# A change to a kernel

A Trainium2 kernel in raw Bass. Each change is traced through the code before it is run; then its result is given, and at the end why.

## The inputs

The reference program's inputs, by name, type and shape:

~~~text
x: float32 [32, 64, 1024]
cond_128: float32 [32, 128]
L0_cond_W0: float32 [128, 128]
L0_cond_b0: float32 [128]
L0_cond_W1: float32 [128, 128]
L0_cond_b1: float32 [128]
L0_cond_W2: float32 [128, 8]
L0_cond_b2: float32 [8]
L0_cond_weight: float32 [8, 64, 64, 1]
L0_cond_bias_k: float32 [8, 64]
L0_ffn_W_base: float32 [1024, 1024]
L0_ffn_gate_W: float32 [8, 1024]
L0_ffn_A: float32 [8, 8, 1024]
L0_ffn_B: float32 [8, 1024, 8]
~~~

## The kernel

This version passes the check below. Parts that the changes do not touch are left out, as marked.

~~~python
import concourse.bass as bass
from concourse import mybir
from contextlib import ExitStack
F32 = mybir.dt.float32
F32R = mybir.dt.float32r
U32 = mybir.dt.uint32
I32 = mybir.dt.int32
ACT = mybir.ActivationFunctionType
ALU = mybir.AluOpType
AX = mybir.AxisListType
P = 128
BATCH, CH, D = 32, 64, 1024
TOK = BATCH * CH
TILES = TOK // P
PAIRS = TILES // 2
KC = D // P
K = 8
E, R = 8, 8
ER = E * R
SCALING = 2.0
HID = 128
GZ = E + ER
OG = P // K // 2
NG = CH // OG
REP = P // K
AGG_BANK = 2
GS = 160
WB = 366
HK = 4
TS = 256
ROW_HI, ROW_LO = 64, 96
NAT = 3
G = 3
WIDTH = [364, 366, 366]
FIRST = [0, 364, 730]
NCOL = GZ + D
assert sum(WIDTH) == NCOL
SKIP = [GZ, 0, 0]
OUT0 = [0, WIDTH[0] - GZ, WIDTH[0] - GZ + WIDTH[1]]
OUTN = [WIDTH[0] - GZ, WIDTH[1], WIDTH[2]]
C_EMB, C_W0, C_W1, C_W2 = 0, 32, 160, 288
C_B0, C_B1, C_B2 = 296, 297, 298
C_MLP = 306
C_BK = 306
C_WL = C_BK + P
C_ALL = C_WL + NG * P
PC = 2
PIECES = G * KC // PC
PER_G = KC // PC
def build(nc, x, xt, wext, wn, bt, small, out):
    x_t = x.rearrange("b c h -> (b c) h").rearrange("(t p) h -> t p h", p=P)
    out_t = out.rearrange("b c h -> (b c) h").rearrange("(t p) h -> t p h", p=P)
    with ExitStack() as ctx:
        def sb(name, shape, dt=F32):
            return ctx.enter_context(nc.sbuf_tensor(name, shape, dt))
        def ps(name):
            return ctx.enter_context(nc.psum_tensor(name, [P, 512], F32))
        def sem(name):
            return ctx.enter_context(nc.semaphore(name))
        def over(name, shape, at, dt=F32):
            return nc.alloc_sbuf_tensor_at(name, shape, dt, offset=at)
        def place():
            return (nc.sbuf_base + 31) // 32 * 32
        raw_at = place()
        w_raw = sb("w_raw", [P, KC * NCOL])
        x_nat = over("x_nat", [P, 2, D], raw_at)
        u2 = over("u2", [P, WB], raw_at + 8192)
# ... lines 68 to 71 left out
        c22 = over("c22", [P, WB], late_at + 4096)
        S_AT = {1: 5568, 2: 19328, 3: 9664, 4: 15232}
# ... lines 74 to 87 left out
        w_hi = sb("w_hi", [P, KC * NCOL], F32R)
        w_lo = sb("w_lo", [P, KC * NCOL], F32R)
# ... lines 90 to 108 left out
        z_lo = sb("z_lo", [P, NCOL], F32R)
# ... lines 110 to 149 left out
        o_ps = [ps(f"o_ps{g}") for g in range(G)]
# ... lines 151 to 153 left out
        par_loaded = sem("par_loaded")
        bt_loaded = sem("bt_loaded")
        x0_loaded = [sem("x0_loaded_first"), sem("x0_loaded_second")]
        x1_loaded = [sem("x1_loaded_first"), sem("x1_loaded_second")]
        xt_loaded = [sem("xt_loaded_even"), sem("xt_loaded_odd")]
        xn_loaded = [sem("xn_loaded_even"), sem("xn_loaded_odd")]
        w_loaded = [sem(f"w_loaded{n}") for n in range(PIECES)]
        out_stored = [sem("out_stored_even"), sem("out_stored_odd")]
        consts = sem("consts")
        ones_ready = sem("ones_ready")
        ones32_ready = sem("ones32_ready")
        zeros_ready = sem("zeros_ready")
        expert_ready = sem("expert_ready")
# ... lines 167 to 171 left out
        att_mm = sem("att_mm")
        diag_ready = sem("diag_ready")
        bias_mm = sem("bias_mm")
        bias_ready = sem("bias_ready")
        agg_mm = sem("agg_mm")
        agg_ready = sem("agg_ready")
        w0_hi_ready = sem("w0_hi_ready")
        w_hi_ready = sem("w_hi_ready")
        w_lo_ready = sem("w_lo_ready")
        g_part_ready = sem("g_part_ready")
        g_sum_mm = sem("g_sum_mm")
        g_sum_ready = sem("g_sum_ready")
        late_biased = sem("late_biased")
        bias_t_mm = sem("bias_t_mm")
# ... lines 186 to 191 left out
        t_lo_ready = sem("t_lo_ready")
        zz_done = sem("zz_done")
        p_done = sem("p_done")
        oo_done = sem("oo_done")
        ll_done = sem("ll_done")
        emptied = sem("emptied")
        zz_hi = sem("zz_hi")
        zz_lo = sem("zz_lo")
        u_done = sem("u_done")
        p1_copied = sem("p1_copied")
        s_added = sem("s_added")
        s_hi_ready = sem("s_hi_ready")
        s_lo_ready = sem("s_lo_ready")
# ... lines 205 to 227 left out
        x01_lo_ready = sem("x01_lo_ready")
        z_done = sem("z_done")
        z_hi_ready = sem("z_hi_ready")
        z_lo_ready = sem("z_lo_ready")
        blk_hi_ready = sem("blk_hi_ready")
        blk_lo_ready = sem("blk_lo_ready")
        o_done = sem("o_done")
# ... lines 235 to 240 left out
        GATE_STEPS = 13
        Z_FIRST = [(0, 0), (1, 0), (0, 1), (0, 2), (1, 1), (1, 2)]
        agg_banks = [o_ps[1], o_ps[2], t_ps, z_ps[2]]
        GG = 17
        NP, NU, NO, NS = 7, 5, 6, 4
        J0 = 2
        bank_z, bank_a, bank_b, bank_c = z_ps[0], z_ps[1], z_ps[2], s_ps
        bank_f0 = t_ps
        T_RAW = {1: 4, 2: 10, 3: 8, 4: 6}
        def w_cols(w, g, k):
            at = KC * FIRST[g] + k * WIDTH[g]
            return w[:, at:at + WIDTH[g]]
        def piece(w, n):
            g, q = n // PER_G, n % PER_G
            at = KC * FIRST[g] + q * PC * WIDTH[g]
            return w[:, at:at + PC * WIDTH[g]]
        def x_half(half):
            return slice(half * D // 2, (half + 1) * D // 2)
        def z_at(t, g):
            return o_ps[0] if isinstance(t, int) and (t, g) == (0, 0) else z_ps[g]
        def z_place(t, g):
            if isinstance(t, int) and (t, g) in Z_FIRST:
                return Z_FIRST.index((t, g)) + 1
            return G * t + g + 1
        def z_cols(z, g):
            return z[:, FIRST[g]:FIRST[g] + WIDTH[g]]
        block = ctx.enter_context(nc.Block())
        @block.sync
        def _(sp):
            def load_xt(t, parity):
                sp.dma_start(xt_raw[:, parity, :], xt[t]).then_inc(xt_loaded[parity], 16)
            def load_xn(t, parity):
                sp.dma_start(x_nat[:, parity, :], x_t[t]).then_inc(xn_loaded[parity], 16)
            sp.dma_start(par[:, 0:C_MLP], small[:, 0:C_MLP]).then_inc(mlp_loaded, 16)
            def load_x01(t, half):
                cols = x_half(half)
                sp.dma_start(xt_raw[:, t, cols], xt[t][:, cols]).then_inc((x0_loaded, x1_loaded)[t][half], 16)
            def load_w(n):
                sp.dma_start(piece(w_raw, n), piece(wext, n)).then_inc(w_loaded[n], 16)
            load_x01(0, 0)
            load_w(0)
            load_x01(1, 0)
            load_w(1)
            load_x01(0, 1)
            load_x01(1, 1)
            load_w(2)
            load_w(3)
# ... lines 288 to 290 left out
            for half in range(2):
                sp.dma_start(out_sb[half * ER:(half + 1) * ER, 0, :], bt).then_inc(bt_loaded, 16)
            sp.wait_ge(x01_lo_ready, 3)
            load_xt(2, 0)
            sp.wait_ge(w_lo_ready, PER_G)
            sp.wait_ge(g_part_ready, 1)
            load_xn(0, 0)
            load_xn(1, 1)
            def load_wn(n):
                sp.dma_start(w_nat[:, n % NAT, :], wn[n * P:(n + 1) * P, :]).then_inc(wn_loaded[n % NAT], 16)
            for n in range(NAT):
                load_wn(n)
            sp.wait_ge(x01_lo_ready, 4)
            load_xt(3, 1)
            for n in range(NAT, KC):
                sp.wait_ge(r_step, n - NAT + 1)
                load_wn(n)
            def load_rows(t):
                for row, src in ((ROW_HI, bias_t_hi), (ROW_HI + 1, bias_t_lo), (ROW_LO, bias_t_hi)):
                    sp.dma_start(lora_b[row:row + 1, t % 2, :].bitcast(F32),
                                 src[t:t + 1, :].bitcast(F32)).then_inc(row_loaded[t % 2], 16)
            def step(j, parity, keep=False):
                t = 2 * j + parity
                sp.wait_ge(evacuated, G * t)
                if not keep:
                    sp.dma_start(out_t[t - 1], out_sb[:, 1 - parity, :]).then_inc(out_stored[1 - parity], 16)
                load_xn(t + 1, 1 - parity)
                load_rows(t + 1)
# ... lines 319 to 330 left out
            def store(t, lo, hi):
                sp.dma_start(out_t[t][:, lo:hi], out_sb[:, t % 2, lo:hi]).then_inc(out_stored[t % 2], 16)
# ... lines 333 to 378 left out
            def diagonal(n):
                pool.wait_ge(r_step, n + 1)
                nc.gpsimd.tensor_scalar(r_diag[:, n, :], ident[:, :], r_col[:, n:n + 1], None,
                                        ALU.mult).then_inc(diag_step, 1)
# ... lines 383 to 389 left out
        def _(act):
            def x1_high(half):
                cols = x_half(half)
                act.wait_ge(x1_loaded[half], 16)
                nc.scalar.activation(xt_hi[:, 1, cols], xt_raw[:, 1, cols],
                                     ACT.Copy).then_inc((x1_hi_ready, x_hi_ready)[half], 1)
            def x_high(j, parity, first=False):
                t = 2 * j + parity
                act.wait_ge(xt_loaded[parity], j * 16)
                act.wait_ge(z_done, z_place(0, G - 1) if first else G * (t - 1))
                nc.scalar.activation(xt_hi[:, parity, :], xt_raw[:, parity, :], ACT.Copy).then_inc(x_hi_ready, 1)
            def w_high(n):
                act.wait_ge(w_loaded[n], 16)
                nc.scalar.activation(piece(w_hi, n), piece(w_raw, n), ACT.Copy).then_inc(w_hi_ready, 1)
            def z_high(t, g, first=False):
                act.wait_ge(z_done, z_place(t, g))
                if not first:
                    act.wait_ge(o_done, G * (t - 1) + g + 1)
                nc.scalar.activation(z_cols(z_hi, g), z_at(t, g)[:, 0:WIDTH[g]], ACT.Copy).then_inc(z_hi_ready, 1)
            def block_high(t, parity, first=False):
                if not first:
                    act.wait_ge(o_done, G * (t - 1))
                for s in range(2):
                    rows = slice(CH * s, CH * (s + 1))
                    nc.scalar.activation(blk_hi[rows, parity, rows],
                                         agg[rows, bass.ds(t, 1), :].rearrange("p t c -> p (t c)"),
                                         ACT.Copy).then_inc(blk_hi_ready, 1)
            def row_sum(n):
                act.wait_ge(wn_loaded[n % NAT], 16 * (n // NAT + 1))
                nc.scalar.activation(w_nat[:, n % NAT, :], w_nat[:, n % NAT, :], ACT.Copy,
                                     accum_out=r_col[:, n:n + 1]).then_inc(r_step, 1)
            def sum_copy(h):
                act.wait_ge(sum_mm, h + 1)
                act.wait_ge(main_done, 2 * G)
                cols = x_half(h)
                nc.scalar.activation(b_lo[ROW_LO:ROW_LO + 1, cols], s_ps[ROW_LO:ROW_LO + 1, :],
                                     ACT.Copy).then_inc(row_hi_ready, 1)
                nc.scalar.activation(b_lo[ROW_HI:ROW_HI + 2, cols], s_ps[ROW_HI:ROW_HI + 2, :],
                                     ACT.Copy).then_inc(row_hi_ready, 1)
                nc.scalar.activation(w_sum[:, cols], s_ps[:, :],
                                     ACT.Copy).then_inc(sum_ready, 1)
            def lora_copy(t):
                act.wait_ge(lora_t_mm, t + 1)
                nc.scalar.activation(lora_t[:, t % 2, :], t_ps[:, 0:P], ACT.Copy).then_inc(lora_t_ready, 1)
                nc.scalar.activation(lora_b[0:ER, t % 2, :], t_ps[0:ER, 0:P], ACT.Copy).then_inc(lora_t_ready, 1)
            def t_high(n, h):
                dst, src = (t_hi[n][:, h * 2 * WB:(h + 1) * 2 * WB], T_RAW[n]) if n != 3 else (piece(w_hi, 8 + h), 8)
                nc.scalar.activation(dst, piece(w_raw, src + h), ACT.Copy).then_inc(t_hi_ready, 1)
# ... lines 438 to 461 left out
            def ratio_exp(t):
                act.wait_ge(gate_step, GATE_STEPS * t + 3)
                nc.scalar.activation(ratio[:, 0:1], top[:, 0:1], ACT.Exp, bias=top[:, 1:2],
                                     scale=-1.0).then_inc(ratio_ready, 1)
# ... lines 466 to 519 left out
            step(1, 1)
            def zz_high(q, n, src, g):
                nc.scalar.activation(z_cols(z_hi, g), src, ACT.Copy).then_inc(zz_hi, 1)
            def ss_high(q, n):
                act.wait_ge(s_added, NS * q + n)
                nc.scalar.activation(s_hi[n][:, :], s_raw[n % 2 if n != 4 else 1][:, :], ACT.Copy).then_inc(s_hi_ready, 1)
            def xx_high(j, parity):
                act.wait_ge(xt_loaded[parity], j * 16)
                nc.scalar.activation(xt_hi[:, parity, :], xt_raw[:, parity, :], ACT.Copy).then_inc(xx_hi, 1)
            def bb_high(t, parity):
                for s in range(2):
                    rows = slice(CH * s, CH * (s + 1))
                    nc.scalar.activation(blk_hi[rows, parity, rows],
                                         agg[rows, bass.ds(t, 1), :].rearrange("p t c -> p (t c)"),
                                         ACT.Copy).then_inc(bb_hi, 1)
            def tt_copy(q, i):
                act.wait_ge(tt_mm, 2 * q + 2)
                cols = slice(P * i, P * (i + 1))
                nc.scalar.activation(lora_t[:, i, :], bank_z[:, cols], ACT.Copy).then_inc(tt_copied, 1)
                nc.scalar.activation(lora_b[0:ER, i, :], bank_z[0:ER, cols], ACT.Copy).then_inc(tt_copied, 1)
            def pair(j, first=False, last=False):
                q = j - J0
                if first:
                    z_high(2 * J0 - 1, 2)
                    lora_copy(2 * J0 - 1)
                    act.wait_ge(z_done, G * 2 * J0)
                    xx_high(j, 1)
                    t_high(3, 0)
                    t_high(3, 1)
                    act.wait_ge(t_lo_ready, 6)
                else:
                    act.wait_ge(u_done, NU * q)
                    zz_high(q - 1, 5, u2[:, :], 2)
                    act.wait_ge(p_done, NP * q)
                    xx_high(j, 1)
                ss_high(q, 1)
                if not first:
                    act.wait_ge(oo_done, NO * q - 2)
                    zz_high(q - 1, 6, c22[:, :], 2)
                ss_high(q, 2)
                act.wait_ge(zz_done, 2 * q + 1)
                if first:
                    act.wait_ge(o_done, G * (2 * J0 - 1) + 1)
                zz_high(q, 1, bank_z[:, 0:WIDTH[0]], 0)
                if first:
                    act.wait_ge(t_lo_ready, 8)
                ss_high(q, 3)
                if first:
                    act.wait_ge(o_done, G * 2 * J0)
                else:
                    act.wait_ge(oo_done, NO * q)
                bb_high(2 * j, 0)
                bb_high(2 * j + 1, 1)
                act.wait_ge(zz_done, 2 * q + 2)
                act.wait_ge(oo_done, NO * q + 1)
                zz_high(q, 2, bank_c[:, 0:WIDTH[0]], 0)
                ss_high(q, 4)
                act.wait_ge(p_done, NP * q + 1)
                if not first:
                    act.wait_ge(zz_lo, NO * q)
                nc.scalar.activation(u2[:, :], bank_a[:, 0:WB], ACT.Copy).then_inc(p1_copied, 1)
                act.wait_ge(gg_step, GG * q + 5)
                for i in range(2):
                    nc.scalar.activation(ratio2[:, i, :], top2[:, i, 0:1], ACT.Exp, bias=top2[:, i, 1:2],
                                         scale=-1.0).then_inc(gg_ratio, 1)
                if last:
                    act.wait_ge(u_done, NU * q + 3)
                    act.wait_ge(p_done, NP * q + 3)
                    nc.scalar.activation(zl_hi[:, :], c22[:, :], ACT.Copy).then_inc(last_hi, 1)
                act.wait_ge(p_done, NP * q + 5)
                if not last:
                    xx_high(j + 1, 0)
                zz_high(q, 3, bank_a[:, 0:WB], 1)
                tt_copy(q, 0)
                tt_copy(q, 1)
                act.wait_ge(u_done, NU * q + 4)
                act.wait_ge(oo_done, NO * q + 3)
                zz_high(q, 4, u3[:, :], 1)
            pair(J0, first=True)
            with act.Fori(J0 + 1, PAIRS - 1) as j:
                pair(j)
            pair(PAIRS - 1, last=True)
            q = PAIRS - 1 - J0
            act.wait_ge(u_done, NU * (q + 1))
            zz_high(q, 5, u2[:, :], 2)
        @block.vector
        def _(dve):
            def x_low(t, half):
                cols = x_half(half)
                nc.vector.tensor_tensor(xt_lo[:, t, cols], xt_raw[:, t, cols],
                                        xt_hi[:, t, cols].bitcast(F32), ALU.subtract).then_inc(x01_lo_ready, 1)
            def w_low(n):
                dve.wait_ge(w0_hi_ready if n == 0 else w_hi_ready, max(n, 1))
                nc.vector.tensor_tensor(piece(w_lo, n), piece(w_raw, n), piece(w_hi, n).bitcast(F32),
                                        ALU.subtract).then_inc(w_lo_ready, 1)
            def z_low(t, g):
                dve.wait_ge(z_hi_ready, G * t + g + 1)
                nc.vector.tensor_tensor(z_cols(z_lo, g), z_at(t, g)[:, 0:WIDTH[g]], z_cols(z_hi, g).bitcast(F32),
                                        ALU.subtract).then_inc(z_lo_ready, 1)
            def block_low(t, parity):
                dve.wait_ge(blk_hi_ready, 2 * t + 2)
                for s in range(2):
                    rows = slice(CH * s, CH * (s + 1))
                    nc.vector.tensor_tensor(blk_lo[rows, parity, rows],
                                            agg[rows, bass.ds(t, 1), :].rearrange("p t c -> p (t c)"),
                                            blk_hi[rows, parity, rows].bitcast(F32),
                                            ALU.subtract).then_inc(blk_lo_ready, 1)
            def x_low_next(t, parity):
                dve.wait_ge(x_hi_ready, t)
                nc.vector.tensor_tensor(xt_lo[:, parity, :], xt_raw[:, parity, :],
                                        xt_hi[:, parity, :].bitcast(F32), ALU.subtract).then_inc(x_lo_ready, 1)
            def row_low(h):
                cols = x_half(h)
                dve.wait_ge(row_hi_ready, 2 * h + 1)
                dve.wait_ge(sum_ready, h + 1)
                nc.vector.tensor_tensor(b_lo[ROW_LO:ROW_LO + 1, cols], s_ps[ROW_LO:ROW_LO + 1, :],
                                        b_lo[ROW_LO:ROW_LO + 1, cols].bitcast(F32),
                                        ALU.subtract).then_inc(row_lo_ready, 1)
            def gating(t):
                base = GATE_STEPS * t
                dve.wait_ge(o_done, G * t + 1)
                nc.vector.scalar_tensor_tensor(logits[:, :], w_gate[:, 0:E], bias[:, bass.ds(t, 1)],
                                               o_ps[0][:, 0:E], ALU.mult, ALU.add).then_inc(gate_step, 1)
                dve.wait_ge(gate_step, base + 1)
                nc.vector.scalar_tensor_tensor(z_a[:, :], w_gate[:, E:GZ], bias[:, bass.ds(t, 1)],
                                               o_ps[0][:, E:GZ], ALU.mult, ALU.add).then_inc(gate_step, 1)
                nc.vector.max(top[:, :], logits[:, :]).then_inc(gate_step, 1)
                dve.wait_ge(ratio_ready, t + 1)
                nc.vector.tensor_scalar(denom[:, :], ratio[:, :], 1.0, 1.0 / SCALING,
# ... lines 649 to 675 left out
            def add_out(j, parity, first=False, groups=range(G)):
                t = 2 * j + parity
                dve.wait_ge(xn_loaded[parity], (j + 1) * 16)
                if not first:
                    dve.wait_ge(out_stored[parity], j * 16)
                for g in groups:
                    cols = slice(OUT0[g], OUT0[g] + OUTN[g])
                    dve.wait_ge(main_done, G * t + g + 1)
                    nc.vector.tensor_tensor(out_sb[:, parity, cols], o_ps[g][:, SKIP[g]:SKIP[g] + OUTN[g]],
                                            x_nat[:, parity, cols], ALU.add).then_inc(evacuated, 1)
            def late_bias(t):
                nc.vector.scalar_tensor_tensor(out_sb[:, t, :], w_sum[:, :], bias[:, t:t + 1], out_sb[:, t, :],
                                               ALU.mult, ALU.add).then_inc(late_biased, 1)
            def t_sum(n, h):
                a, b = {1: (8, 4), 3: (10, 8), 2: (10, 4), 4: (6, 10)}[n]
                nc.vector.tensor_tensor(piece(w_raw, T_RAW[n] + h), piece(w_raw, a + h), piece(w_raw, b + h),
                                        ALU.subtract).then_inc(t_add, 1)
            def t_low(n, h):
                dve.wait_ge(t_hi_ready, {1: 0, 2: 2, 4: 4, 3: 6}[n] + h + 1)
                hi, lo = (t_hi[n], t_lo[n]) if n != 3 else (w_hi, w_lo)
                at = slice(h * 2 * WB, (h + 1) * 2 * WB) if n != 3 else slice(KC * FIRST[2] + h * 2 * WB,
                                                                            KC * FIRST[2] + (h + 1) * 2 * WB)
                nc.vector.tensor_tensor(lo[:, at], piece(w_raw, T_RAW[n] + h), hi[:, at].bitcast(F32),
                                        ALU.subtract).then_inc(t_lo_ready, 1)
# ... lines 700 to 732 left out
            def x0_high(half):
                cols = x_half(half)
                dve.wait_ge(x0_loaded[half], 16)
                nc.vector.tensor_copy(xt_hi[:, 0, cols], xt_raw[:, 0, cols]).then_inc(x0_hi_ready, 1)
                dve.wait_ge(x0_hi_ready, half + 1)
            x0_high(0)
            x_low(0, 0)
            dve.wait_ge(w_loaded[0], 16)
            nc.vector.tensor_copy(piece(w_hi, 0), piece(w_raw, 0)).then_inc(w0_hi_ready, 1)
            w_low(0)
            dve.wait_ge(x1_hi_ready, 1)
            x_low(1, 0)
            dve.wait_ge(mlp_mm, 3)
            nc.vector.tensor_reduce(att_max[:, 0:1], s_ps[0:BATCH, 64:64 + K], AX.X, ALU.max,
                                    negate=True).then_inc(att_step, 1)
            w_low(1)
# ... lines 749 to 755 left out
            nc.vector.tensor_scalar(att_rep[:, :, :], att_exp[:, None, :].to_broadcast([BATCH, REP, K]),
                                    att_inv[:, 0:1], None, ALU.mult).then_inc(att_step, 1)
            w_low(2)
            w_low(3)
# ... lines 760 to 797 left out
            def first_tile_out(g):
                cols = slice(OUT0[g], OUT0[g] + OUTN[g])
                dve.wait_ge(main_done, g + 1)
                nc.vector.tensor_tensor(out_sb[:, 0, cols], o_ps[g][:, SKIP[g]:SKIP[g] + OUTN[g]],
                                        x_nat[:, 0, cols], ALU.add).then_inc(evacuated, 1)
# ... lines 803 to 817 left out
            def zz_low(n, src, g):
                dve.wait_ge(zz_hi, n)
                nc.vector.tensor_tensor(z_cols(z_lo, g), src, z_cols(z_hi, g).bitcast(F32),
                                        ALU.subtract).then_inc(zz_lo, 1)
            def ss_add(q, n):
                a, b, op = {1: (xt_raw[:, 1, 0:D // 2], xt_raw[:, 1, D // 2:D], ALU.add),
                            2: (s_raw[1][:, :], xt_raw[:, 0, 0:D // 2], ALU.subtract),
                            3: (xt_raw[:, 0, 0:D // 2], xt_raw[:, 1, 0:D // 2], ALU.subtract),
                            4: (xt_raw[:, 0, D // 2:D], s_raw[0][:, :], ALU.subtract)}[n]
                nc.vector.tensor_tensor(s_raw[n % 2 if n != 4 else 1][:, :], a, b, op).then_inc(s_added, 1)
            def ss_low(q, n):
                dve.wait_ge(s_hi_ready, NS * q + n)
                nc.vector.tensor_tensor(s_lo[n][:, :], s_raw[n % 2 if n != 4 else 1][:, :],
                                        s_hi[n][:, :].bitcast(F32), ALU.subtract).then_inc(s_lo_ready, 1)
            def xx_low(n, parity):
                dve.wait_ge(xx_hi, n)
                nc.vector.tensor_tensor(xt_lo[:, parity, :], xt_raw[:, parity, :],
                                        xt_hi[:, parity, :].bitcast(F32), ALU.subtract).then_inc(xx_lo, 1)
            def bb_low(q, t, parity):
                dve.wait_ge(bb_hi, 4 * q + 2 * parity + 2)
                for s in range(2):
                    rows = slice(CH * s, CH * (s + 1))
                    nc.vector.tensor_tensor(blk_lo[rows, parity, rows],
                                            agg[rows, bass.ds(t, 1), :].rearrange("p t c -> p (t c)"),
                                            blk_hi[rows, parity, rows].bitcast(F32),
                                            ALU.subtract).then_inc(bb_lo, 1)
            def empty(n, bank, parity, g):
                dve.wait_ge(ll_done, n)
                cols = slice(OUT0[g], OUT0[g] + OUTN[g])
                nc.vector.tensor_tensor(out_sb[:, parity, cols], bank[:, SKIP[g]:SKIP[g] + OUTN[g]],
                                        x_nat[:, parity, cols], ALU.add).then_inc(emptied, 1)
            def gating2(q, j, first):
                base = GG * q
                banks = (o_ps[0], bank_f0)
                def biased(i, cols):
                    nc.vector.scalar_tensor_tensor(zg[:, i, cols], w_gate[:, cols], bias[:, bass.ds(2 * j + i, 1)],
                                                   banks[i][:, cols], ALU.mult, ALU.add).then_inc(gg_step, 1)
# ... lines 855 to 894 left out
                nc.vector.tensor_tensor(split2[:, :, 1, :], lora2[:, :, :], split2[:, :, 0, :].bitcast(F32),
                                        ALU.subtract).then_inc(gg_step, 1)
            def u_step(out, a, b):
                nc.vector.tensor_tensor(out[:, :], a[:, :], b[:, 0:WB], ALU.add).then_inc(u_done, 1)
            def pair(j, first=False, last=False):
                q = j - J0
                if first:
                    z_low(2 * J0 - 1, 2)
                    xx_low(1, 1)
                    t_low(4, 0)
                    t_low(4, 1)
                    dve.wait_ge(xt_loaded[0], 16 * j)
                    dve.wait_ge(xt_loaded[1], 16 * j)
                    ss_add(q, 1)
                    t_low(3, 0)
                    t_low(3, 1)
                    dve.wait_ge(s_added, 1)
                    ss_add(q, 2)
                    ss_low(q, 1)
                    add_out(J0 - 1, 1)
                    zz_low(1, bank_z[:, 0:WIDTH[0]], 0)
                else:
                    dve.wait_ge(p_done, NP * q)
                    u_step(u2, u2, bank_c)
                    xx_low(2 * q + 1, 1)
                    zz_low(NO * q - 1, u2[:, :], 2)
                    dve.wait_ge(xt_loaded[0], 16 * j)
                    dve.wait_ge(xt_loaded[1], 16 * j)
                    dve.wait_ge(s_lo_ready, NS * q)
                    ss_add(q, 1)
                    empty(NO * q - 3, o_ps[2], 0, 2)
                    zz_low(NO * q, c22[:, :], 2)
                    dve.wait_ge(s_added, NS * q + 1)
                    ss_add(q, 2)
                    ss_low(q, 1)
                    zz_low(NO * q + 1, bank_z[:, 0:WIDTH[0]], 0)
                    dve.wait_ge(xn_loaded[1], 16 * j)
                    dve.wait_ge(out_stored[1], 16 * (j - 1))
                    empty(NO * q - 2, bank_f0, 1, 0)
                    empty(NO * q - 1, o_ps[1], 1, 1)
                    empty(NO * q, o_ps[2], 1, 2)
                ss_low(q, 2)
                dve.wait_ge(s_lo_ready, NS * q + 1)
                ss_add(q, 3)
                bb_low(q, 2 * j, 0)
                bb_low(q, 2 * j + 1, 1)
                ss_low(q, 3)
                dve.wait_ge(s_lo_ready, NS * q + 3)
                ss_add(q, 4)
                zz_low(NO * q + 2, bank_c[:, 0:WIDTH[0]], 0)
                ss_low(q, 4)
                dve.wait_ge(p_done, NP * q + 2)
                dve.wait_ge(p1_copied, q + 1)
                u_step(u2, u2, bank_b)
                gating2(q, j, first)
                dve.wait_ge(p_done, NP * q + 4)
                dve.wait_ge(u_done, NU * q + 1)
                u_step(u3, u2, bank_b)
                dve.wait_ge(u_done, NU * q + 2)
                u_step(c22, u3, bank_c)
                if last:
                    dve.wait_ge(last_hi, 1)
                    nc.vector.tensor_tensor(zl_lo[:, :], c22[:, :], zl_hi[:, :].bitcast(F32),
                                            ALU.subtract).then_inc(last_lo, 1)
                else:
                    xx_low(2 * q + 2, 0)
                zz_low(NO * q + 3, bank_a[:, 0:WB], 1)
                dve.wait_ge(p_done, NP * q + 6)
                dve.wait_ge(u_done, NU * q + 3)
                u_step(u3, u2, bank_b)
                dve.wait_ge(xn_loaded[0], 16 * (j + 1))
                dve.wait_ge(out_stored[0], 16 * j)
                empty(NO * q + 1, o_ps[0], 0, 0)
# ... lines 968 to 973 left out
            q = PAIRS - 1 - J0
            dve.wait_ge(p_done, NP * (q + 1))
            u_step(u2, u2, bank_c)
            dve.wait_ge(xn_loaded[1], 16 * PAIRS)
# ... lines 978 to 984 left out
        def _(pe):
            def z_group(t, parity, g, chunks=range(KC), by_piece=False, bank_free=False):
                if not bank_free:
                    pe.wait_ge(z_lo_ready, G * (t - 1) + g + 1)
                for k in chunks:
                    if by_piece and k % PC == 0:
                        pe.wait_ge(w_lo_ready, PER_G * g + k // PC + 1)
                    hi = xt_hi[:, parity, k * P:(k + 1) * P]
                    lo = xt_lo[:, parity, k * P:(k + 1) * P]
                    dst = z_at(t, g)[:, 0:WIDTH[g]]
                    nc.tensor.matmul(dst, hi, w_cols(w_hi, g, k), start=(k == 0), stop=False)
                    nc.tensor.matmul(dst, hi, w_cols(w_lo, g, k), start=False, stop=False)
                    last = nc.tensor.matmul(dst, lo, w_cols(w_hi, g, k), start=False, stop=(k == KC - 1))
                if k == KC - 1:
                    last.then_inc(z_done, 1)
            def o_group(t, parity, g, bank_free=False, start=True):
                pe.wait_ge(z_hi_ready, G * t + g + 1)
                if g == 0:
                    pe.wait_ge(blk_lo_ready, 2 * (t + 1))
                if not bank_free:
                    pe.wait_ge(evacuated, G * (t - 1) + g + 1)
                dst = o_ps[g][:, 0:WIDTH[g]]
                nc.tensor.matmul(dst, blk_hi[:, parity, :], z_cols(z_hi, g), start=start, stop=False,
                                 skip_group_check=True)
                nc.tensor.matmul(dst, blk_lo[:, parity, :], z_cols(z_hi, g), start=False, stop=False,
                                 skip_group_check=True)
                pe.wait_ge(z_lo_ready, G * t + g + 1)
                nc.tensor.matmul(dst, blk_hi[:, parity, :], z_cols(z_lo, g), start=False, stop=not start,
                                 skip_group_check=True).then_inc(o_done, 1)
            def lora_pair(dst, i, cols):
                nc.tensor.matmul(dst, lora_t[:, i, :], b_hi[:, cols], start=False, stop=False, skip_group_check=True)
                return nc.tensor.matmul(dst, lora_b[:, i, :], b_lo[:, cols], start=False, stop=True,
                                        skip_group_check=True)
            def lora_groups(t):
                pe.wait_ge(lora_t_ready, 2 * (t + 1))
                if t >= 2:
                    pe.wait_ge(row_loaded[t % 2], 48)
                for g in range(G):
                    cols = slice(OUT0[g], OUT0[g] + OUTN[g])
                    dst = o_ps[g][:, SKIP[g]:SKIP[g] + OUTN[g]]
                    lora_pair(dst, t % 2, cols).then_inc(main_done, 1)
            def transpose_lora(t):
                pe.wait_ge(gate_step, GATE_STEPS * (t + 1))
                nc.tensor.matmul(t_ps[:, 0:P], lora_split[:, :, :].rearrange("p a c -> p (a c)"), ident_r[:, :],
                                 start=True, stop=True).then_inc(lora_t_mm, 1)
            def row_sums(h):
                if h > 0:
                    pe.wait_ge(sum_ready, h)
                    pe.wait_ge(row_lo_ready, h)
                pe.wait_ge(diag_step, 4 * (h + 1))
                nc.tensor.matmul(s_ps[:, :], ones_32[:, :],
                                 r_diag[:, 4 * h:4 * (h + 1), :].rearrange("p n c -> p (n c)"),
                                 start=True, stop=True).then_inc(sum_mm, 1)
            def step(j, parity, sums=False, late=False):
# ... lines 1039 to 1057 left out
                transpose_lora(t)
            def warm(n):
                for _ in range(n):
                    nc.tensor.matmul(t_ps[:, :], ones_r[:, :], ones_r[:, None, :].to_broadcast([P, 4, P]),
                                     start=True, stop=True)
# ... lines 1063 to 1072 left out
            pe.wait_ge(mlp_g, 2)
            pe.wait_ge(consts, 1)
            nc.tensor.matmul(s_ps[0:BATCH, 64:64 + K], act_g[:, 1, :], par[:, C_W2:C_W2 + K],
                             start=True, stop=False)
            nc.tensor.matmul(s_ps[0:BATCH, 64:64 + K], ones[:, :], par[0:1, C_B2:C_B2 + K],
                             start=False, stop=True).then_inc(mlp_mm, 1)
            warm(4)
            def first_z(t, q):
                pe.wait_ge(x01_lo_ready, 1 + t + 2 * (q // 2))
                z_group(t, t, 0, chunks=range(PC * q, PC * (q + 1)), by_piece=True, bank_free=True)
            first_z(0, 0)
            first_z(1, 0)
            first_z(0, 1)
            pe.wait_ge(att_step, 3)
            pe.wait_ge(consts, 5)
            nc.tensor.matmul(s_ps[:, 96:96 + BATCH], att_rep[:, :, :].rearrange("b o k -> b (o k)"),
                             ident32[:, :], start=True, stop=True).then_inc(att_mm, 1)
# ... lines 1090 to 1113 left out
            pe.wait_ge(agg_ready, NG // AGG_BANK)
            pe.wait_ge(z_lo_ready, 1)
            o_group(0, 0, 0, bank_free=True)
            z_group(0, 0, 2, by_piece=True, bank_free=True)
# ... lines 1118 to 1135 left out
            def z_zero(parity, chunks):
                dst = (bank_z, bank_c)[parity][:, 0:WIDTH[0]]
                for k in chunks:
                    hi = xt_hi[:, parity, k * P:(k + 1) * P]
                    lo = xt_lo[:, parity, k * P:(k + 1) * P]
                    nc.tensor.matmul(dst, hi, w_cols(w_hi, 0, k), start=(k == 0), stop=False)
                    nc.tensor.matmul(dst, hi, w_cols(w_lo, 0, k), start=False, stop=False)
                    mm = nc.tensor.matmul(dst, lo, w_cols(w_hi, 0, k), start=False, stop=(k == KC - 1))
                if k == KC - 1:
                    mm.then_inc(zz_done, 1)
            def x_part(parity, half):
                cols = lambda k: slice((HK * half + k) * P, (HK * half + k + 1) * P)
                return lambda k: (xt_hi[:, parity, cols(k)], xt_lo[:, parity, cols(k)])
            def s_part(n):
                return lambda k: (s_hi[n][:, k * P:(k + 1) * P], s_lo[n][:, k * P:(k + 1) * P])
            def w_part(g, half):
                return lambda k: (w_cols(w_hi, g, HK * half + k), w_cols(w_lo, g, HK * half + k))
            def t_part(n):
                return lambda k: (t_hi[n][:, k * WB:(k + 1) * WB], t_lo[n][:, k * WB:(k + 1) * WB])
            def product(bank, a, b, start=True, stop=True):
                dst = bank[:, 0:WB]
                for k in range(HK):
                    (a_hi, a_lo), (c_hi, c_lo) = a(k), b(k)
                    nc.tensor.matmul(dst, a_hi, c_hi, start=start and k == 0, stop=False, skip_group_check=True)
                    nc.tensor.matmul(dst, a_hi, c_lo, start=False, stop=False, skip_group_check=True)
                    mm = nc.tensor.matmul(dst, a_lo, c_hi, start=False, stop=k == HK - 1, skip_group_check=True)
                mm.then_inc(p_done, 1)
            def mixed(bank, parity, g, n, hi=None, lo=None):
                hi, lo = (z_cols(z_hi, g), z_cols(z_lo, g)) if hi is None else (hi[:, :], lo[:, :])
                dst = bank[:, 0:WIDTH[g]]
                if n is not None:
                    pe.wait_ge(zz_hi, n)
                    pe.wait_ge(zz_lo, n)
                nc.tensor.matmul(dst, blk_hi[:, parity, :], hi, start=True, stop=False, skip_group_check=True)
                nc.tensor.matmul(dst, blk_lo[:, parity, :], hi, start=False, stop=False, skip_group_check=True)
                nc.tensor.matmul(dst, blk_hi[:, parity, :], lo, start=False, stop=False,
                                 skip_group_check=True).then_inc(oo_done, 1)
            def lora_out(bank, parity, g):
                cols = slice(OUT0[g], OUT0[g] + OUTN[g])
                lora_pair(bank[:, SKIP[g]:SKIP[g] + OUTN[g]], parity, cols).then_inc(ll_done, 1)
            def pair(j, first=False, last=False):
                q = j - J0
                if first:
                    pe.wait_ge(x_lo_ready, 2 * J0 - 1)
                    pe.wait_ge(z_lo_ready, G * (2 * J0 - 1) + 1)
                else:
                    pe.wait_ge(xx_lo, 2 * q)
                    pe.wait_ge(tt_copied, 4 * q)
                z_zero(0, range(HK))
                if first:
                    o_group(2 * J0 - 1, 1, 2)
                    lora_groups(2 * J0 - 1)
                    z_zero(0, range(HK, KC))
                else:
                    mixed(o_ps[2], 0, 2, NO * q - 1)
                    lora_out(o_ps[2], 0, 2)
                    z_zero(0, range(HK, KC))
                    pe.wait_ge(emptied, NO * q - 4)
                    mixed(o_ps[1], 1, 1, NO * q - 2)
                    pe.wait_ge(row_loaded[1], 48 * (j - 1))
                    lora_out(bank_f0, 1, 0)
                    lora_out(o_ps[1], 1, 1)
                    pe.wait_ge(u_done, NU * q)
                pe.wait_ge(xx_lo, 2 * q + 1)
                z_zero(1, range(HK))
                if not first:
                    pe.wait_ge(emptied, NO * q - 3)
                    mixed(o_ps[2], 1, 2, NO * q)
                    lora_out(o_ps[2], 1, 2)
                z_zero(1, range(HK, KC))
                pe.wait_ge(bb_lo, 4 * q + 2)
                if first:
                    pe.wait_ge(evacuated, G * (2 * J0 - 1) + 1)
                else:
                    pe.wait_ge(emptied, NO * q - 5)
                mixed(o_ps[0], 0, 0, NO * q + 1)
                if first:
                    pe.wait_ge(z_lo_ready, G * 2 * J0)
                else:
                    pe.wait_ge(u_done, NU * q - 1)
                product(bank_a, x_part(0, 0), w_part(1, 0), stop=False)
                pe.wait_ge(s_lo_ready, NS * q + 2)
                if first:
                    pe.wait_ge(t_lo_ready, 8)
                product(bank_b, s_part(2), t_part(2))
                pe.wait_ge(bb_lo, 4 * q + 4)
                if not first:
                    pe.wait_ge(emptied, NO * q - 2)
                mixed(bank_f0, 1, 0, NO * q + 2)
                product(bank_c, s_part(1), t_part(1), stop=False)
                pe.wait_ge(u_done, NU * q + 1)
                pe.wait_ge(s_lo_ready, NS * q + 3)
                product(bank_b, s_part(3), w_part(2, 0), stop=False)
                pe.wait_ge(p1_copied, q + 1)
                product(bank_a, x_part(0, 1), w_part(1, 1), start=False)
                pe.wait_ge(gg_step, GG * (q + 1))
                for i in range(2):
                    nc.tensor.matmul(bank_z[:, P * i:P * (i + 1)], split2[:, i, :, :].rearrange("p a c -> p (a c)"),
                                     ident_r[:, :], start=True, stop=True).then_inc(tt_mm, 1)
                pe.wait_ge(u_done, NU * q + 2)
                product(bank_b, x_part(1, 1), t_part(4), start=False)
                if first:
                    pe.wait_ge(evacuated, G * 2 * J0)
                else:
                    pe.wait_ge(emptied, NO * q)
# ... lines 1241 to 1244 left out
                lora_out(o_ps[1], 0, 1)
                pe.wait_ge(u_done, NU * q + 3)
                pe.wait_ge(s_lo_ready, NS * q + 4)
                product(bank_c, s_part(4), w_part(2, 1), start=False)
            pair(J0, first=True)
# ... lines 1250 to 1264 left out
def kernel(**inputs):
# ... lines 1266 to 1272 left out
    wext = np.concatenate([wt[:, :, f:f + n].reshape(P, KC * n) for f, n in zip(FIRST, WIDTH)], axis=1)
# ... lines 1274 to 1293 left out
    aps = [nc.dram_tensor(k, v.shape, mb.dt.from_np(v.dtype), kind="ExternalInput").ap() for k, v in arrays.items()]
    out = nc.dram_tensor("out_0", (BATCH, CH, D), mb.dt.float32, kind="ExternalOutput").ap()
# ... lines 1296 to 1299 left out
~~~

## The check

Each version is built for the chip and then run in the instruction-level simulator with its race detector on. The run must end, and the outputs must be finite and agree with the reference within bounds. A version can fail by a data race, a semaphore race, a deadlock, NaN or inf, wrong values, a read of memory that it has not written, or a refusal by the build. The simulator fills memory that was never written with NaN and refuses most reads of bytes that still belong to an earlier tile.

## Change 1, to the kernel above

~~~diff
--- before.py
+++ after.py
@@ -157,7 +157,7 @@
         x1_loaded = [sem("x1_loaded_first"), sem("x1_loaded_second")]
         xt_loaded = [sem("xt_loaded_even"), sem("xt_loaded_odd")]
         xn_loaded = [sem("xn_loaded_even"), sem("xn_loaded_odd")]
-        w_loaded = [sem(f"w_loaded{n}") for n in range(PIECES)]
+        w_loaded = [None] + [sem(f"w_loaded{n}") for n in range(1, PIECES)]
         out_stored = [sem("out_stored_even"), sem("out_stored_odd")]
         consts = sem("consts")
         ones_ready = sem("ones_ready")
@@ -175,7 +175,9 @@
         bias_ready = sem("bias_ready")
         agg_mm = sem("agg_mm")
         agg_ready = sem("agg_ready")
+        w0_loaded = [sem("w0_loaded_chunk0"), sem("w0_loaded_chunk1")]
         w0_hi_ready = sem("w0_hi_ready")
+        w0_lo_ready = sem("w0_lo_ready")
         w_hi_ready = sem("w_hi_ready")
         w_lo_ready = sem("w_lo_ready")
         g_part_ready = sem("g_part_ready")
@@ -278,7 +280,8 @@
             def load_w(n):
                 sp.dma_start(piece(w_raw, n), piece(wext, n)).then_inc(w_loaded[n], 16)
             load_x01(0, 0)
-            load_w(0)
+            for k in range(PC):
+                sp.dma_start(w_cols(w_raw, 0, k), w_cols(wext, 0, k)).then_inc(w0_loaded[k], 16)
             load_x01(1, 0)
             load_w(1)
             load_x01(0, 1)
@@ -546,38 +549,42 @@
                     xx_high(j, 1)
                     t_high(3, 0)
                     t_high(3, 1)
-                    act.wait_ge(t_lo_ready, 6)
                 else:
+                    act.wait_ge(p_done, NP * q - 1)
+                    xx_high(j, 1)
                     act.wait_ge(u_done, NU * q)
                     zz_high(q - 1, 5, u2[:, :], 2)
-                    act.wait_ge(p_done, NP * q)
-                    xx_high(j, 1)
-                ss_high(q, 1)
-                if not first:
-                    act.wait_ge(oo_done, NO * q - 2)
-                    zz_high(q - 1, 6, c22[:, :], 2)
-                ss_high(q, 2)
+                    ss_high(q, 1)
                 act.wait_ge(zz_done, 2 * q + 1)
                 if first:
                     act.wait_ge(o_done, G * (2 * J0 - 1) + 1)
                 zz_high(q, 1, bank_z[:, 0:WIDTH[0]], 0)
                 if first:
-                    act.wait_ge(t_lo_ready, 8)
-                ss_high(q, 3)
+                    act.wait_ge(o_done, G * (2 * J0 - 1))
+                else:
+                    act.wait_ge(oo_done, NO * q - 2)
+                bb_high(2 * j, 0)
+                if not first:
+                    zz_high(q - 1, 6, c22[:, :], 2)
+                ss_high(q, 2)
                 if first:
+                    act.wait_ge(t_lo_ready, 6)
+                    ss_high(q, 1)
                     act.wait_ge(o_done, G * 2 * J0)
                 else:
                     act.wait_ge(oo_done, NO * q)
-                bb_high(2 * j, 0)
                 bb_high(2 * j + 1, 1)
+                if first:
+                    act.wait_ge(t_lo_ready, 8)
+                ss_high(q, 3)
+                ss_high(q, 4)
+                act.wait_ge(p_done, NP * q + 1)
+                if not first:
+                    act.wait_ge(zz_lo, NO * q - 1)
+                nc.scalar.activation(u2[:, :], bank_a[:, 0:WB], ACT.Copy).then_inc(p1_copied, 1)
                 act.wait_ge(zz_done, 2 * q + 2)
                 act.wait_ge(oo_done, NO * q + 1)
                 zz_high(q, 2, bank_c[:, 0:WIDTH[0]], 0)
-                ss_high(q, 4)
-                act.wait_ge(p_done, NP * q + 1)
-                if not first:
-                    act.wait_ge(zz_lo, NO * q)
-                nc.scalar.activation(u2[:, :], bank_a[:, 0:WB], ACT.Copy).then_inc(p1_copied, 1)
                 act.wait_ge(gg_step, GG * q + 5)
                 for i in range(2):
                     nc.scalar.activation(ratio2[:, i, :], top2[:, i, 0:1], ACT.Exp, bias=top2[:, i, 1:2],
@@ -587,10 +594,10 @@
                     act.wait_ge(p_done, NP * q + 3)
                     nc.scalar.activation(zl_hi[:, :], c22[:, :], ACT.Copy).then_inc(last_hi, 1)
                 act.wait_ge(p_done, NP * q + 5)
+                zz_high(q, 3, bank_a[:, 0:WB], 1)
+                tt_copy(q, 0)
                 if not last:
                     xx_high(j + 1, 0)
-                zz_high(q, 3, bank_a[:, 0:WB], 1)
-                tt_copy(q, 0)
                 tt_copy(q, 1)
                 act.wait_ge(u_done, NU * q + 4)
                 act.wait_ge(oo_done, NO * q + 3)
@@ -609,7 +616,7 @@
                 nc.vector.tensor_tensor(xt_lo[:, t, cols], xt_raw[:, t, cols],
                                         xt_hi[:, t, cols].bitcast(F32), ALU.subtract).then_inc(x01_lo_ready, 1)
             def w_low(n):
-                dve.wait_ge(w0_hi_ready if n == 0 else w_hi_ready, max(n, 1))
+                dve.wait_ge(w_hi_ready, n)
                 nc.vector.tensor_tensor(piece(w_lo, n), piece(w_raw, n), piece(w_hi, n).bitcast(F32),
                                         ALU.subtract).then_inc(w_lo_ready, 1)
             def z_low(t, g):
@@ -737,9 +744,12 @@
                 dve.wait_ge(x0_hi_ready, half + 1)
             x0_high(0)
             x_low(0, 0)
-            dve.wait_ge(w_loaded[0], 16)
-            nc.vector.tensor_copy(piece(w_hi, 0), piece(w_raw, 0)).then_inc(w0_hi_ready, 1)
-            w_low(0)
+            for k in range(PC):
+                dve.wait_ge(w0_loaded[k], 16)
+                nc.vector.tensor_copy(w_cols(w_hi, 0, k), w_cols(w_raw, 0, k)).then_inc(w0_hi_ready, 1)
+                dve.wait_ge(w0_hi_ready, k + 1)
+                nc.vector.tensor_tensor(w_cols(w_lo, 0, k), w_cols(w_raw, 0, k), w_cols(w_hi, 0, k).bitcast(F32),
+                                        ALU.subtract).then_inc(w0_lo_ready if k < PC - 1 else w_lo_ready, 1)
             dve.wait_ge(x1_hi_ready, 1)
             x_low(1, 0)
             dve.wait_ge(mlp_mm, 3)
@@ -903,46 +913,45 @@
                     xx_low(1, 1)
                     t_low(4, 0)
                     t_low(4, 1)
-                    dve.wait_ge(xt_loaded[0], 16 * j)
-                    dve.wait_ge(xt_loaded[1], 16 * j)
-                    ss_add(q, 1)
-                    t_low(3, 0)
-                    t_low(3, 1)
-                    dve.wait_ge(s_added, 1)
-                    ss_add(q, 2)
-                    ss_low(q, 1)
-                    add_out(J0 - 1, 1)
-                    zz_low(1, bank_z[:, 0:WIDTH[0]], 0)
                 else:
                     dve.wait_ge(p_done, NP * q)
                     u_step(u2, u2, bank_c)
                     xx_low(2 * q + 1, 1)
                     zz_low(NO * q - 1, u2[:, :], 2)
-                    dve.wait_ge(xt_loaded[0], 16 * j)
-                    dve.wait_ge(xt_loaded[1], 16 * j)
                     dve.wait_ge(s_lo_ready, NS * q)
-                    ss_add(q, 1)
+                dve.wait_ge(xt_loaded[0], 16 * j)
+                dve.wait_ge(xt_loaded[1], 16 * j)
+                ss_add(q, 1)
+                dve.wait_ge(s_added, NS * q + 1)
+                ss_add(q, 2)
+                zz_low(1 if first else NO * q, bank_z[:, 0:WIDTH[0]], 0)
+                if first:
+                    bb_low(q, 2 * j, 0)
+                    add_out(J0 - 1, 1)
+                    t_low(3, 0)
+                    t_low(3, 1)
+                    ss_low(q, 2)
+                    ss_low(q, 1)
+                else:
                     empty(NO * q - 3, o_ps[2], 0, 2)
-                    zz_low(NO * q, c22[:, :], 2)
-                    dve.wait_ge(s_added, NS * q + 1)
-                    ss_add(q, 2)
-                    ss_low(q, 1)
-                    zz_low(NO * q + 1, bank_z[:, 0:WIDTH[0]], 0)
+                    bb_low(q, 2 * j, 0)
+                    zz_low(NO * q + 1, c22[:, :], 2)
                     dve.wait_ge(xn_loaded[1], 16 * j)
                     dve.wait_ge(out_stored[1], 16 * (j - 1))
                     empty(NO * q - 2, bank_f0, 1, 0)
                     empty(NO * q - 1, o_ps[1], 1, 1)
+                    ss_low(q, 1)
+                    ss_low(q, 2)
+                dve.wait_ge(s_lo_ready, NS * q + 2)
+                ss_add(q, 3)
+                if not first:
                     empty(NO * q, o_ps[2], 1, 2)
-                ss_low(q, 2)
-                dve.wait_ge(s_lo_ready, NS * q + 1)
-                ss_add(q, 3)
-                bb_low(q, 2 * j, 0)
                 bb_low(q, 2 * j + 1, 1)
                 ss_low(q, 3)
                 dve.wait_ge(s_lo_ready, NS * q + 3)
                 ss_add(q, 4)
+                ss_low(q, 4)
                 zz_low(NO * q + 2, bank_c[:, 0:WIDTH[0]], 0)
-                ss_low(q, 4)
                 dve.wait_ge(p_done, NP * q + 2)
                 dve.wait_ge(p1_copied, q + 1)
                 u_step(u2, u2, bank_b)
@@ -956,9 +965,9 @@
                     dve.wait_ge(last_hi, 1)
                     nc.vector.tensor_tensor(zl_lo[:, :], c22[:, :], zl_hi[:, :].bitcast(F32),
                                             ALU.subtract).then_inc(last_lo, 1)
-                else:
+                zz_low(NO * q + 3, bank_a[:, 0:WB], 1)
+                if not last:
                     xx_low(2 * q + 2, 0)
-                zz_low(NO * q + 3, bank_a[:, 0:WB], 1)
                 dve.wait_ge(p_done, NP * q + 6)
                 dve.wait_ge(u_done, NU * q + 3)
                 u_step(u3, u2, bank_b)
@@ -1076,11 +1085,14 @@
                              start=True, stop=False)
             nc.tensor.matmul(s_ps[0:BATCH, 64:64 + K], ones[:, :], par[0:1, C_B2:C_B2 + K],
                              start=False, stop=True).then_inc(mlp_mm, 1)
-            warm(4)
             def first_z(t, q):
                 pe.wait_ge(x01_lo_ready, 1 + t + 2 * (q // 2))
                 z_group(t, t, 0, chunks=range(PC * q, PC * (q + 1)), by_piece=True, bank_free=True)
-            first_z(0, 0)
+            pe.wait_ge(x01_lo_ready, 1)
+            pe.wait_ge(w0_lo_ready, 1)
+            z_group(0, 0, 0, chunks=range(1), bank_free=True)
+            pe.wait_ge(w_lo_ready, 1)
+            z_group(0, 0, 0, chunks=range(1, PC), bank_free=True)
             first_z(1, 0)
             first_z(0, 1)
             pe.wait_ge(att_step, 3)
@@ -1181,15 +1193,15 @@
                 else:
                     pe.wait_ge(xx_lo, 2 * q)
                     pe.wait_ge(tt_copied, 4 * q)
-                z_zero(0, range(HK))
                 if first:
+                    z_zero(0, range(HK))
                     o_group(2 * J0 - 1, 1, 2)
                     lora_groups(2 * J0 - 1)
                     z_zero(0, range(HK, KC))
                 else:
+                    z_zero(0, range(KC))
                     mixed(o_ps[2], 0, 2, NO * q - 1)
                     lora_out(o_ps[2], 0, 2)
-                    z_zero(0, range(HK, KC))
                     pe.wait_ge(emptied, NO * q - 4)
                     mixed(o_ps[1], 1, 1, NO * q - 2)
                     pe.wait_ge(row_loaded[1], 48 * (j - 1))
@@ -1200,20 +1212,20 @@
                 z_zero(1, range(HK))
                 if not first:
                     pe.wait_ge(emptied, NO * q - 3)
-                    mixed(o_ps[2], 1, 2, NO * q)
+                    mixed(o_ps[2], 1, 2, NO * q + 1)
                     lora_out(o_ps[2], 1, 2)
                 z_zero(1, range(HK, KC))
+                if first:
+                    pe.wait_ge(z_lo_ready, G * 2 * J0)
+                else:
+                    pe.wait_ge(u_done, NU * q - 1)
+                product(bank_a, x_part(0, 0), w_part(1, 0), stop=False)
                 pe.wait_ge(bb_lo, 4 * q + 2)
                 if first:
                     pe.wait_ge(evacuated, G * (2 * J0 - 1) + 1)
                 else:
                     pe.wait_ge(emptied, NO * q - 5)
-                mixed(o_ps[0], 0, 0, NO * q + 1)
-                if first:
-                    pe.wait_ge(z_lo_ready, G * 2 * J0)
-                else:
-                    pe.wait_ge(u_done, NU * q - 1)
-                product(bank_a, x_part(0, 0), w_part(1, 0), stop=False)
+                mixed(o_ps[0], 0, 0, 1 if first else NO * q)
                 pe.wait_ge(s_lo_ready, NS * q + 2)
                 if first:
                     pe.wait_ge(t_lo_ready, 8)
~~~

### Trace

**Step 1. Hunks, in order.**
- `w_loaded[0]` becomes None.
- New semaphores are `w0_loaded[2]` and `w0_lo_ready`.
- SP loads piece 0 as two 364-column chunks.
- ACT `pair` reorders xx_high, the c22 copy, ss_high, bb_high and the u2 copy, with changed waits. xx_high(j+1,0) moves after `tt_copy(q, 0)`.
- `w_low` waits on `w_hi_ready` only.
- DVE splits and subtracts piece 0 per chunk.
- DVE `pair` is reordered and the zz_low numbers change. `xx_low(2q+2, 0)` moves later.
- PE drops `warm(4)`, and chunks 0 and 1 of tile 0 get separate waits.
- PE `pair` runs z_zero(0) whole for later pairs. The bank_a product moves before mixed(o_ps[0]), and the mixed counts change.

**Step 2. Piece 0.** `w_cols(w_raw,0,k)` covers columns 0..363 and 364..727, together exactly piece 0. Each chunk has its own load semaphore waited at 16, so no count mixes two DMAs. The copy raises w0_hi_ready to k+1 and DVE waits for it before the subtract. Chunk 0's subtract raises w0_lo_ready; chunk 1's raises w_lo_ready to 1, the old value. `w_low(n)` for n=1.. waits w_hi_ready n, as `max(n, 1)` gave. The printed load_w calls start at 1, so None is not indexed.

**Step 3. PE start.** `z_group(... range(1))` starts with k=0, start=True, after x01_lo_ready 1 and w0_lo_ready 1. range(1,2) uses start=False after w_lo_ready 1. `k == KC - 1` is false, so z_done does not move. `warm(4)` only wrote discarded sums to t_ps.

**Step 4. Does x_nat's load overwrite w_raw chunk 0 while DVE reads it?** SP waits `w_lo_ready, PER_G`. Chunk 0's subtract does not raise that semaphore. It precedes the four that do on the DVE queue, which the Trainium skill's PSUM page calls strict FIFO; an engine-attached increment fires on completion. The last of those increments therefore follows the chunk 0 subtract. The order rests on in-order DVE completion.

**Step 5. zz_hi numbering.** Pair q=0 gives bank_z=1, bank_c=2, bank_a=3, u3=4. Pair q=1 gives u2=5, bank_z=6, c22=7, bank_c=8. DVE waits 5, 6, 7, 8 with the same sources. PE mixed waits are 5 for (o_ps[2],0), 4 for (o_ps[1],1), 7 for (o_ps[2],1), 6 for o_ps[0] and 8 for bank_f0. A middle q=3 gives 17, 18, 19, 20 in both. The epilogue u2 copy is still fifth of its pair.

**Step 6. Is z_hi group 0 overwritten early?** The old order waited oo_done 6q-2 first; now `zz_done, 2q+1` stands before it. z_zero(0) comes after the previous mixed(bank_f0) on PE, and the TensorE page states that matmuls complete in program order. Closed. z_hi group 2 for c22 still follows `oo_done, NO*q-2`, the end of mixed(o_ps[2],0,2): the order is o_ps[0]=1, f0=2, o_ps[1]=3, o_ps[2]=4.

**Step 7. blk buffers.** bb_high(2j,0) follows oo_done 6q-2, the last parity 0 reader. In the first pair o_done 9 covers tile 2. bb_high(2j+1,1) still waits oo_done 6q, or o_done 12. bb_hi and bb_lo counts stay 2 then 4.

**Step 8. u2.** The ACT copy into u2 now waits `zz_lo, NO*q-1`. The u2 reader is `zz_low(NO*q-1, u2...)`, exactly that count, so the weaker wait suffices.

**Step 9. xx_high(j,1) after p_done 7q-1.** This is the previous pair's sixth product, `x_part(1, 1)`, the last parity 1 reader; the seventh uses s_part(4). Closed. xx_high(j+1,0) only moves later, and xx_hi order is unchanged.

**Step 10. First pair, ss_high(q,2) before `t_lo_ready, 6`.** The offsets suggest s_hi[2] over pieces 10 and 11 of w_raw (29216..35072), which t_low(2) reads; the placement line is left out. What orders them? ss_high(2) waits s_added 2, from ss_add(2), which follows t_low(2,0) and t_low(2,1) on DVE. In-order completion closes it, as in step 4. The `t_hi_ready` increments follow ACT's own reads and t_low waits for them, so the same chain covers these reads.

**Step 11. ss counts in the first pair.** ACT issues 2 then 1. DVE's ss_low(2) waits s_hi_ready 2, so both are done; ss_low(1) waits 1. PE waits s_lo_ready 2 before s_part(2). ss_add(3) overwrites s_raw[1] after s_lo_ready 2. In later pairs ss_low(1), then ss_low(2), match ACT's 1, 2. ss_add(4) still follows s_lo_ready 4q+3.

**Step 12. Deadlock, first pair.** PE runs z_zero(0), o_group(3,·,2) and lora_groups without the new DVE work. ACT reaches zz_high(1) through zz_done 1, then bb_high, ss_high(2) and ss_high(1). DVE's zz_low(1), bb_low and add_out follow. evacuated 10 frees mixed(o_ps[0]). s_lo_ready 2 needs ss_high(1), whose t_lo_ready 6 is already met. t_low(3) gives 8 before ss_high(3).

**Step 13. Deadlock, later pair (q=1).** PE does z_zero(0), then mixed on zz 5. ACT gets oo_done 4, does bb_high, c22 and ss_high(2), then waits oo_done 6. PE needs emptied 3 and zz 7 for it; DVE does empty(3), bb_low and zz_low(7) in that order, with no need of oo 6. DVE's empty(4) and empty(5) need only mixed(o_ps[1]) at zz 4 and rows. empty(6) comes after ss_add(3), which lets ss_high(3) go. p_done 8 comes from bank_a, now before the mixed at oo_done 7, so p1_copied is free. tt_copy(q,0) before xx_high(j+1,0) needs gg_step and not xx_low(2q+2). No cycle appears.

**Step 14. Banks.** The bank_a product's earlier write follows u_done 7q-1, or z_lo_ready 12 in the first pair. bank_c's product stays after mixed(bank_f0), which waits zz_lo 6q+2. c22 is rewritten by DVE after its own zz_low. No two engines meet in a bank.

**Step 15. Left-out lines.** SP's waits in the pair loop and part of gating2 are unseen; the p, oo, ll, emptied, s_added and xx counts keep their order, so the printed change does not move them. Two semaphores are added net.

**Step 16. Weighing.** The riskiest accesses are s_hi[2] over w_raw and x_nat over chunk 0. The lines `act.wait_ge(s_added, NS * q + n)` and `sp.wait_ge(w_lo_ready, PER_G)` close them through DVE's in-order completion. Nothing else stays open, so the forecast is a pass.

Verdict before the run: it passes the check (chance of passing: 80 in 100).

### Result

The version passed the check. It also gave the right result on a Trainium2 chip.

## Why change 1 passed

A near version failed with a data race:

~~~text
RaceCondition: Single-core race (core 0)
READ(z_lo) without proper synchronization with prior op WRITE(z_lo) which is DVE instruction #190, but this READ is only synchronized with DVE instructions through #187.
Prior Instruction I-1087 : DVE TensorTensor wait:S[zz_hi]>=R[DVE_tmp_1041] out=[dt.float32r@z_lo_set+730:[[1096, 128], [1, 366]]] in=[dt.float32@c22_55_set:[[366, 128], [1, 366]], dt.float32@z_hi_set+730:[[1096, 128], [1, 366]]] op=AluOpType.subtract  update:S[zz_lo]++1
[cut]
~~~

From that version to this one:

~~~diff
--- before.py
+++ after.py
@@ -581,5 +581,5 @@
                 act.wait_ge(p_done, NP * q + 1)
                 if not first:
-                    act.wait_ge(zz_lo, NO * q)
+                    act.wait_ge(zz_lo, NO * q - 1)
                 nc.scalar.activation(u2[:, :], bank_a[:, 0:WB], ACT.Copy).then_inc(p1_copied, 1)
                 act.wait_ge(zz_done, 2 * q + 2)
@@ -925,5 +925,5 @@
                 dve.wait_ge(s_added, NS * q + 1)
                 ss_add(q, 2)
-                zz_low(NO * q + 1, bank_z[:, 0:WIDTH[0]], 0)
+                zz_low(1 if first else NO * q, bank_z[:, 0:WIDTH[0]], 0)
                 if first:
                     bb_low(q, 2 * j, 0)
@@ -936,5 +936,5 @@
                     empty(NO * q - 3, o_ps[2], 0, 2)
                     bb_low(q, 2 * j, 0)
-                    zz_low(NO * q, c22[:, :], 2)
+                    zz_low(NO * q + 1, c22[:, :], 2)
                     dve.wait_ge(xn_loaded[1], 16 * j)
                     dve.wait_ge(out_stored[1], 16 * (j - 1))
@@ -1213,5 +1213,5 @@
                 if not first:
                     pe.wait_ge(emptied, NO * q - 3)
-                    mixed(o_ps[2], 1, 2, NO * q)
+                    mixed(o_ps[2], 1, 2, NO * q + 1)
                     lora_out(o_ps[2], 1, 2)
                 z_zero(1, range(HK, KC))
@@ -1226,5 +1226,5 @@
                 else:
                     pe.wait_ge(emptied, NO * q - 5)
-                mixed(o_ps[0], 0, 0, NO * q + 1)
+                mixed(o_ps[0], 0, 0, 1 if first else NO * q)
                 pe.wait_ge(s_lo_ready, NS * q + 2)
                 if first:
~~~

The risky place is the count that guards group 2 of z_lo. On DVE the `bank_z` low part now precedes the c22 one, so in a later pair the low parts count `zz_lo` as 6q-1 (u2), 6q (bank_z) and 6q+1 (c22). The line that keeps it right is `mixed(o_ps[2], 1, 2, NO * q + 1)`: PE reads group 2 only after the c22 subtract has counted.

The near version had the same DVE order but kept `mixed(o_ps[2], 1, 2, NO * q)`. At q=1 PE waited for 6, which the bank_z subtract already gives, while c22's was the seventh. The message fits: the unsynchronised prior write is a DVE subtract with out `z_lo_set+730` (FIRST[2]) and in `c22_55_set`. It does not print the reading instruction; that mixed is the likely one.

The two zz_low hunks put the `zz_hi` waits in ACT's new order. With the near numbers, bank_z already waited for 6q+1, so DVE's own reads of z_hi were covered.

The rule comes from the code and the message: of its own semaphore, a counting wait covers only the increments up to its number, so when producers are reordered, a wait whose number falls short of its own data's increment needs a new number, unless another wait already covers that increment.

The trace in hindsight. Step 5 decided it: it recounted 5, 6, 7, 8 and matched the 7 to `(o_ps[2],1)`. Step 14 is false in "follows u_done 7q-1": `NU` is 5, so the wait is 5q-1, the fourth u_step of the previous pair, which DVE issues after the bank_a zz_low. Step 13 is false in "need only mixed(o_ps[1]) at zz 4 and rows": the empties also stand behind `xn_loaded[1]` and `out_stored[1]`, and that mixed waits `emptied, NO * q - 4`. Neither alters the outcome. Steps 10 and 15 rested on left-out lines: the placement of s_hi[2] and SP's pair loop. The pass settles the deadlock doubts of steps 12 and 13, and the chip result agrees.

To carry over. When two producers that share one counting semaphore swap places on their engine, recount for each consumer which increment is its own data's, and check every wait number on every engine, the producers' own included.
